# A change to a kernel

A Trainium2 kernel in Tile for eight cores. Each change is traced through the code before it is run; then its result is given, and at the end why.

## The inputs

From the reference program:

~~~python
kernel_name = 'mk_xattn_seq_d2_seqx_r2_84c247'
~~~

The reference program's inputs, by name, type and shape, before any split over the cores:

~~~text
x: bfloat16 [8, 224, 512]
ctx_1024: bfloat16 [8, 750, 512]
L0_xattn_W_qkv: bfloat16 [1536, 512]
L0_xattn_b_qkv: bfloat16 [1536]
L0_xattn_W_o: bfloat16 [512, 512]
L0_xattn_b_o: bfloat16 [512]
L0_xattn_ln_gamma: bfloat16 [512]
L0_xattn_ln_beta: bfloat16 [512]
L1_xattn_Wq: bfloat16 [512, 512]
L1_xattn_bq: bfloat16 [512]
L1_xattn_Wk: bfloat16 [512, 512]
L1_xattn_bk: bfloat16 [512]
L1_xattn_Wv: bfloat16 [512, 512]
L1_xattn_bv: bfloat16 [512]
L1_xattn_Wo: bfloat16 [512, 512]
L1_xattn_bo: bfloat16 [512]
L1_xattn_gamma: bfloat16 [512]
L1_xattn_beta: bfloat16 [512]
~~~

## The kernel

This version passes the check below.

~~~python
import concourse.tile as tile
import concourse.bass as bass
from concourse import mybir
from concourse.libnrt import PhysicalAddress
from concourse.masks import make_identity
from concourse.replica_groups import get_dma_mask_from_physical, logical_to_physical_core_id
def input_shard_spec():
    a = ("core_a", "core_b", "hbm")
    return {"x": (a, None, None), "ctx_1024": (a, None, None)}
KVN = [128, 128, 128, 128, 128, 110]
HALVES = [(0, 128), (128, 96)]
GROUPS = [(0, 1, 4, 5), (2, 3, 6, 7), (8, 9, 12, 13), (10, 11, 14, 15)]
SCALE = 1.0 / (32.0 ** 0.5)
def kernel(tc, ins, outs):
    nc = tc.nc
    bf = mybir.dt.bfloat16
    f32 = mybir.dt.float32
    AF = mybir.ActivationFunctionType
    ALU = mybir.AluOpType
    out = outs[0]
    import contextlib
    with contextlib.ExitStack() as es:
        sb = es.enter_context(tc.tile_pool(name="sbp", bufs=1))
        wk = es.enter_context(tc.tile_pool(name="wkp", bufs=2))
        ps_s = es.enter_context(tc.tile_pool(name="ps_s", bufs=2, space=bass.MemoryType.PSUM))
        ps_a = es.enter_context(tc.tile_pool(name="ps_a", bufs=1, space=bass.MemoryType.PSUM))
        ps_c = es.enter_context(tc.tile_pool(name="ps_c", bufs=1, space=bass.MemoryType.PSUM))
        ps_m = es.enter_context(tc.tile_pool(name="ps_m", bufs=2, space=bass.MemoryType.PSUM))
        ident = sb.tile([128, 128], bf, name="ident")
        make_identity(nc, ident[:])
        mhalf = sb.tile([128, 1], f32, name="mhalf")
        nc.gpsimd.memset(mhalf[:], -0.5)
        ctx_n = sb.tile([128, 6, 512], bf, name="ctx_n")
        x_n = sb.tile([128, 2, 512], bf, name="x_n")
        cx = ins["ctx_1024"]
        qkv = ins["L0_xattn_W_qkv"]
        c5 = cx[0, 0:640, :].rearrange("(k p) d -> p k d", p=128)
        wkn = sb.tile([128, 2, 512], bf, name="wkn")
        wqn = sb.tile([128, 2, 512], bf, name="wqn")
        wk_src = qkv[512:1024, :].rearrange("(t p) i -> p t i", p=128)
        wq_src = qkv[0:512, :].rearrange("(t p) i -> p t i", p=128)
        nc.sync.dma_start(out=wkn[:, 0, :], in_=wk_src[:, 0, :])
        nc.sync.dma_start(out=ctx_n[:, 0:2, :], in_=c5[:, 0:2, :])
        nc.sync.dma_start(out=ctx_n[:, 2:4, :], in_=c5[:, 2:4, :])
        nc.sync.dma_start(out=wqn[:, 0, :], in_=wq_src[:, 0, :])
        nc.sync.dma_start(out=x_n[:, 0, :], in_=ins["x"][0, 0:128, :])
        nc.sync.dma_start(out=ctx_n[:, 4, :], in_=c5[:, 4, :])
        nc.sync.dma_start(out=ctx_n[:110, 5, :], in_=cx[0, 640:750, :])
        nc.sync.dma_start(out=wkn[:, 1, :], in_=wk_src[:, 1, :])
        nc.sync.dma_start(out=x_n[:96, 1, :], in_=ins["x"][0, 128:224, :])
        nc.sync.dma_start(out=wqn[:, 1, :], in_=wq_src[:, 1, :])
        biasA_n = sb.tile([12, 128], bf, name="biasA_n")
        biasB_n = sb.tile([20, 128], bf, name="biasB_n")
        def row(ap):
            return ap.rearrange("(t p) -> t p", p=128)
        nc.gpsimd.dma_start(out=biasA_n[:], in_=row(ins["L0_xattn_b_qkv"][:]))
        for i, nm in enumerate(["L1_xattn_bq", "L1_xattn_bk", "L0_xattn_ln_gamma", "L0_xattn_ln_beta", "L1_xattn_bv"]):
            nc.gpsimd.dma_start(out=biasB_n[4 * i:4 * i + 4, :], in_=row(ins[nm][:]))
        BQ = [0, 12]
        BK = [4, 16]
        G0, B0 = 20, 24
        BV = [8, 28]
        WT = {}
        def loadw(nm, ap):
            t = sb.tile([128, 4, 512], bf, name="wt_" + nm)
            nc.sync.dma_start_transpose(out=t[:], in_=ap)
            WT[nm] = t
        WT["k0"] = sb.tile([128, 4, 512], bf, name="wt_k0")
        WT["q0"] = sb.tile([128, 4, 512], bf, name="wt_q0")
        def bcast(nm, ap, eng=None):
            t = sb.tile([128, 512], bf, name=nm)
            (eng or nc.sync).dma_start(out=t[:], in_=ap.partition_broadcast(128))
            return t
        loadw("v0", qkv[1024:1536, :])
        nc.sync.dma_start_transpose(out=WT["k0"][:, :, 256:512], in_=qkv[768:1024, :])
        nc.sync.dma_start_transpose(out=WT["q0"][:, :, 256:512], in_=qkv[256:512, :])
        loadw("k1", ins["L1_xattn_Wk"][:, :])
        loadw("o0", ins["L0_xattn_W_o"][:, :])
        bob = [bcast("bob0", ins["L0_xattn_b_o"][:])]
        loadw("q1", ins["L1_xattn_Wq"][:, :])
        loadw("v1", ins["L1_xattn_Wv"][:, :])
        bob.append(bcast("bob1", ins["L1_xattn_bo"][:]))
        gb0 = bcast("gb0", ins["L0_xattn_ln_gamma"][:])
        bb0 = bcast("bb0", ins["L0_xattn_ln_beta"][:])
        loadw("o1", ins["L1_xattn_Wo"][:, :])
        gb1 = bcast("gb1", ins["L1_xattn_gamma"][:])
        bb1 = bcast("bb1", ins["L1_xattn_beta"][:])
        P = []
        for i in range(24):
            t = sb.tile([128, 2, 4, 128], bf, name=f"P{i}")
            if i >= 12:
                nc.gpsimd.memset(t[:, :, :, 96:128], 0.0)
            P.append(t)
        pcount = [0]
        ctxT = sb.tile([128, 4, 768], bf, name="ctxT")
        xT = sb.tile([128, 4, 224], bf, name="xT")
        x1T = sb.tile([128, 4, 224], bf, name="x1T")
        biasT = sb.tile([128, 32], f32, name="biasT")
        KT = [sb.tile([128, 4, 768], bf, name=f"KT{l}") for l in range(2)]
        QT = [sb.tile([128, 4, 224], bf, name=f"QT{l}") for l in range(2)]
        V = [sb.tile([128, 6, 16, 33], bf, name=f"V{l}") for l in range(2)]
        for l in range(2):
            nc.gpsimd.memset(KT[l][:, :, 750:768], 0.0)
            nc.gpsimd.memset(V[l][:, :, :, 32:33], 1.0)
        def T(dst_ps, src, n):
            nc.tensor.transpose(dst_ps, src, ident[:n, :n])
        TAGS = {"m": ps_m, "s": ps_s, "c": ps_c, "av": ps_a}
        def pro_ps(tag):
            return TAGS[tag].tile([128, 4, 128], bf, name="ptr", tag=tag)
        def evac(dst, src, eng):
            if eng == 0:
                nc.vector.tensor_copy(dst, src)
            else:
                nc.scalar.copy(dst, src)
        def tr_ctx(k, eng, tag):
            n = KVN[k]
            pt = pro_ps(tag)
            for j in range(4):
                T(pt[:, j, :n], ctx_n[:n, k, j * 128:(j + 1) * 128], n)
            evac(ctxT[:, :, k * 128:k * 128 + n], pt[:, :, :n], eng)
        def tr_x(hf, eng, tag):
            q0, qn = HALVES[hf]
            pt = pro_ps(tag)
            for j in range(4):
                T(pt[:, j, :qn], x_n[:qn, hf, j * 128:(j + 1) * 128], qn)
            evac(xT[:, :, q0:q0 + qn], pt[:, :, :qn], eng)
        def tr_w(nm, src, t, eng, tag):
            pt = pro_ps(tag)
            for j in range(4):
                T(pt[:, j, :], src[:, t, j * 128:(j + 1) * 128], 128)
            evac(WT[nm][:, :, t * 128:(t + 1) * 128], pt[:], eng)
        def tr_bias(src, n, off, tag="c"):
            pt = TAGS[tag].tile([128, 20], bf, name="ptb", tag=tag)
            T(pt[:, :n], src[:, :], n)
            nc.vector.tensor_copy(biasT[:, off:off + n], pt[:, :n])
        KC = [(0, 512), (512, 238)]
        KC = [(0, 512), (512, 238), (0, 256), (256, 256)]
        def kproj(l, t, c, act=False):
            c0, cn = KC[c]
            pk = ps_m.tile([128, 512], f32, name="pk", tag="m")
            for j in range(4):
                nc.tensor.matmul(pk[:, :cn], WT[f"k{l}"][:, j, t * 128:(t + 1) * 128],
                                 ctxT[:, j, c0:c0 + cn], start=(j == 0), stop=(j == 3))
            bias = biasT[:, BK[l] + t:BK[l] + t + 1]
            if act:
                nc.scalar.activation(KT[l][:, t, c0:c0 + cn], pk[:, :cn], AF.Identity, bias=bias)
            else:
                nc.vector.tensor_scalar(KT[l][:, t, c0:c0 + cn], pk[:, :cn], bias, None, op0=ALU.add)
        def vproj(l, k, act=False):
            n = KVN[k]
            pv = ps_m.tile([128, 16, 32], f32, name="pv", tag="m")
            for j in range(4):
                nc.tensor.matmul(pv[:n], ctxT[:, j, k * 128:k * 128 + n], WT[f"v{l}"][:, j, :],
                                 start=(j == 0), stop=(j == 3))
            if act:
                nc.scalar.copy(V[l][:n, k, :, 0:32], pv[:n])
            else:
                nc.vector.tensor_copy(V[l][:n, k, :, 0:32], pv[:n])
        def qproj0(t, q0=0, q1=224, tag="c"):
            pq = TAGS[tag].tile([128, 224], f32, name="pq", tag=tag)
            for j in range(4):
                nc.tensor.matmul(pq[:, :q1 - q0], WT["q0"][:, j, t * 128:(t + 1) * 128], xT[:, j, q0:q1],
                                 start=(j == 0), stop=(j == 3))
            nc.vector.tensor_scalar(QT[0][:, t, q0:q1], pq[:, :q1 - q0], biasT[:, BQ[0] + t:BQ[0] + t + 1], None, op0=ALU.add)
        def qproj1(hf):
            q0, qn = HALVES[hf]
            pq = ps_c.tile([128, 4, 128], f32, name="pq1", tag="c")
            for t in range(4):
                for j in range(4):
                    nc.tensor.matmul(pq[:, t, :qn], WT["q1"][:, j, t * 128:(t + 1) * 128],
                                     x1T[:, j, q0:q0 + qn], start=(j == 0), stop=(j == 3))
            nc.vector.tensor_tensor(QT[1][:, :, q0:q0 + qn], pq[:, :, :qn],
                                    biasT[:, BQ[1]:BQ[1] + 4].unsqueeze(2).to_broadcast([128, 4, qn]), op=ALU.add)
        dens = sb.tile([128, 2, 2, 2, 8], f32, name="dens")
        res = {}
        pows = {}
        xr = {}
        ctxT_o = {(l, hf): sb.tile([128, 4, 128], bf, name=f"co{l}{hf}") for l in range(2) for hf in range(2)}
        STEPS = [(l, hf, sg, kind) for l in range(2) for hf in range(2) for sg in range(2) for kind in (0, 2, 1)]
        loc = {}
        def scores(i, parts):
            l, hf, sg, kind = STEPS[i]
            q0, qn = HALVES[hf]
            ss = {p: ps_s.tile([128, 2, 4, 128], f32, name=f"s{p}", tag="s") for p in parts}
            pp = {p: P[(2 * i + p) % len(P)] for p in parts}
            if kind < 2:
                seq = [(2 * sg + kind, k, k) for k in range(4)]
            else:
                seq = [(2 * sg + r, 4 + e, 2 * r + e) for r in range(2) for e in range(2)]
            for t, k, slot in seq:
                for g in range(4):
                    p = g // 2
                    if p not in parts:
                        continue
                    nc.tensor.matmul(ss[p][:, g % 2, slot, :qn], KT[l][32 * g:32 * g + 32, t, k * 128:(k + 1) * 128],
                                     QT[l][32 * g:32 * g + 32, t, q0:q0 + qn], start=True, stop=True,
                                     tile_position=(32 * g, 0))
                    loc[l, hf, 4 * t + g, k] = (pp[p], g % 2, slot)
            for p in parts:
                nc.scalar.activation(pp[p][:, :, :, :qn], ss[p][:, :, :, :qn], AF.Exp, scale=SCALE)
        avt = {}
        KORD = [[0, 1, 2, 3, 4, 5], [4, 5, 0, 1, 2, 3]]
        def av_part(l, hf, t, first, last, tag="av"):
            if first:
                avt[l, hf] = TAGS[tag].tile([128, 8, 33], f32, name="av", tag=tag)
            av = avt[l, hf]
            for h in range(4 * t, 4 * t + 4):
                for i, k in enumerate(KORD[t % 2]):
                    p, b, slot = loc[l, hf, h, k]
                    n = KVN[k]
                    nc.tensor.matmul(av[:, h % 8, :], p[:n, b, slot, :], V[l][:n, k, h, :], start=(i == 0), stop=(i == 5))
            if last:
                q0, qn = HALVES[hf]
                a = 0 if not first or t % 2 == 0 else 4
                z = 4 * (t % 2) + 4
                d = dens[:qn, l, hf, t // 2, a:z]
                nc.vector.reciprocal(d, av[:qn, a:z, 32])
                cn = wk.tile([128, 8, 32], bf, name="cn", tag="cn")
                nc.vector.tensor_tensor(cn[:qn, a:z], av[:qn, a:z, 0:32], d.unsqueeze(2).to_broadcast([qn, z - a, 32]), op=ALU.mult)
                cnt[l, hf, t] = (cn, [(2 * (t // 2) + x, x) for x in range(a // 4, z // 4)])
        cnt = {}
        def tc_part(l, hf, t):
            q0, qn = HALVES[hf]
            cn, js = cnt[l, hf, t]
            pool, tag = (ps_m, "m") if l == 1 and hf == 1 else (ps_c, "c")
            pt = pool.tile([128, 2, 128], bf, name="ptc", tag=tag)
            cf = cn[:].rearrange("p h d -> p (h d)")
            for i, (j, x) in enumerate(js):
                T(pt[:, i, :qn], cf[:qn, x * 128:(x + 1) * 128], qn)
            j0, jn = js[0][0], len(js)
            nc.vector.tensor_tensor(ctxT_o[l, hf][:, j0:j0 + jn, :qn], pt[:, :jn, :qn],
                                    biasT[:, BV[l] + j0:BV[l] + j0 + jn].unsqueeze(2).to_broadcast([128, jn, qn]), op=ALU.add)
        pot = {}
        def po_part(l, hf, js):
            q0, qn = HALVES[hf]
            if (l, hf) not in pot:
                pot[l, hf] = ps_c.tile([128, 512], f32, name="po", tag="c")
                if (l, hf) == (1, 1):
                    for i, part in enumerate(xr[1, 1]):
                        nc.tensor.matmul(pot[l, hf][:qn], ident[:qn, :qn], part[:qn], start=(i == 0), stop=False)
            po = pot[l, hf]
            for j in js:
                nc.tensor.matmul(po[:qn], ctxT_o[l, hf][:, j, :qn], WT[f"o{l}"][:, j, :],
                                 start=(j == 0 and (l, hf) != (1, 1)), stop=(j == 3))
            if not js:
                return
            if js[-1] == 3:
                ln_part(l, hf)
        lnx = {}
        def ln_part(l, hf):
            q0, qn = HALVES[hf]
            po = pot[l, hf]
            if (l, hf) == (1, 1):
                y = po
            else:
                y = wk.tile([128, 512], f32, name="y", tag="y")
                nc.vector.tensor_tensor(y[:qn], po[:qn], xr[l, hf][:qn], op=ALU.add)
            st = wk.tile([128, 6], f32, name="st", tag="st")
            nc.vector.bn_stats(st[:qn], y[:qn])
            mv = wk.tile([128, 2], f32, name="mv", tag="mv")
            nc.vector.bn_aggr(mv[:qn], st[:qn])
            ve = wk.tile([128, 1], f32, name="ve", tag="ve")
            nc.vector.tensor_scalar_add(ve[:qn], mv[:qn, 1:2], 1e-5)
            rs = wk.tile([128, 1], f32, name="rs", tag="rs")
            pows[l, hf] = nc.gpsimd.tensor_tensor(rs[:qn], ve[:qn], mhalf[:qn], op=ALU.pow)
            if l == 0:
                xh = wk.tile([128, 512], bf, name="xh", tag="xh")
                nc.vector.tensor_scalar(xh[:qn], y[:qn], mv[:qn, 0:1], rs[:qn], op0=ALU.subtract, op1=ALU.mult)
                lnx[hf] = xh
            else:
                yo = sb.tile([128, 512], bf, name=f"yo{hf}")
                tt = wk.tile([128, 512], f32, name="tt", tag="tt")
                if hf == 0:
                    nc.gpsimd.tensor_scalar(tt[:qn], y[:qn], mv[:qn, 0:1], rs[:qn], op0=ALU.subtract, op1=ALU.mult)
                    nc.gpsimd.tensor_tensor(tt[:qn], tt[:qn], gb1[:qn], op=ALU.mult)
                    nc.gpsimd.tensor_tensor(yo[:qn], tt[:qn], bb1[:qn], op=ALU.add)
                    res[hf] = yo
                    return
                for c in (slice(0, 256), slice(256, 512)):
                    nc.vector.scalar_tensor_tensor(tt[:qn, c], y[:qn, c], mv[:qn, 0:1], gb1[:qn, c], op0=ALU.subtract, op1=ALU.mult)
                for c in (slice(0, 256), slice(256, 512)):
                    nc.vector.scalar_tensor_tensor(yo[:qn, c], tt[:qn, c], rs[:qn], bb1[:qn, c], op0=ALU.mult, op1=ALU.add)
                res[hf] = yo
        def tx_part(hf, tag="av"):
            q0, qn = HALVES[hf]
            xh = lnx[hf]
            pt = TAGS[tag].tile([128, 4, 128], bf, name="ptx", tag=tag)
            for j in range(4):
                T(pt[:, j, :qn], xh[:qn, j * 128:(j + 1) * 128], qn)
            for j in range(4):
                nc.vector.tensor_scalar(x1T[:, j, q0:q0 + qn], pt[:, j, :qn], biasT[:, G0 + j:G0 + j + 1],
                                        biasT[:, B0 + j:B0 + j + 1], op0=ALU.mult, op1=ALU.add)
            t = sb.tile([128, 512], f32, name=f"xr1_{hf}")
            nc.gpsimd.tensor_tensor(t[:qn], xh[:qn], gb0[:qn], op=ALU.mult)
            nc.gpsimd.tensor_tensor(t[:qn], t[:qn], bb0b[:qn], op=ALU.add)
            xr[1, hf] = t
            if hf == 1:
                hi = sb.tile([128, 512], bf, name="xhi")
                lo = sb.tile([128, 512], bf, name="xlo")
                nc.gpsimd.tensor_copy(hi[:qn], t[:qn])
                nc.gpsimd.tensor_tensor(lo[:qn], t[:qn], hi[:qn], op=ALU.subtract)
                xr[1, hf] = (hi, lo)
        warm = sb.tile([128, 128], bf, name="warm")
        nc.vector.memset(warm[:], 0.5)
        wps = ps_a.tile([128, 128], f32, name="wps", tag="av")
        for hf, (q0, qn) in enumerate(HALVES):
            t = sb.tile([128, 512], f32, name=f"xr0_{hf}")
            nc.gpsimd.tensor_tensor(t[:qn], x_n[:qn, hf, :], bob[0][:qn], op=ALU.add)
            xr[0, hf] = t
        bb0b = sb.tile([128, 512], f32, name="bb0b")
        nc.gpsimd.tensor_tensor(bb0b[:], bb0[:], bob[1][:], op=ALU.add)
        S = lambda i: scores(i, (0, 1))
        S0 = lambda i: scores(i, (0,))
        S1 = lambda i: scores(i, (1,))
        AV = lambda l, hf, t: av_part(l, hf, t, t % 2 == 0, t % 2 == 1)
        K, VV, Q, TC, PO, TX, Q1 = kproj, vproj, qproj0, tc_part, po_part, tx_part, qproj1
        ALL = [0, 1, 2, 3]
        with tc.manual_schedule(engines={mybir.EngineType.PE}):
            def W(n, tag="m"):
                for _ in range(n):
                    wt = TAGS[tag].tile([128, 512], f32, name="wt", tag=tag)
                    nc.tensor.matmul(wt[:], ident[:], ctxT[:, 0, 0:512], start=True, stop=True)
            def H():
                wt = ps_m.tile([128, 512], f32, name="wt", tag="m")
                nc.tensor.matmul(wt[:, :256], ident[:], ctxT[:, 0, 0:256], start=True, stop=True)
            for _ in range(18):
                nc.tensor.matmul(wps[:], warm[:], warm[:], start=True, stop=True)
            tr_w("k0", wkn, 0, 0, "m")
            tr_ctx(0, 1, "s")
            tr_ctx(1, 0, "s")
            tr_bias(biasA_n, 12, 0, "m")
            tr_ctx(2, 1, "c")
            tr_ctx(3, 0, "av")
            K(0, 0, 2)
            tr_w("q0", wqn, 0, 1, "m")
            tr_x(0, 0, "s")
            K(0, 0, 3, True)
            Q(0, 0, 128, "c")
            tr_ctx(4, 1, "av")
            tr_ctx(5, 0, "m")
            S(0)
            tr_w("k0", wkn, 1, 0, "av")
            K(0, 0, 1); tr_x(1, 0, "c"); K(0, 1, 1); tr_w("q0", wqn, 1, 0, "av"); Q(0, 128, 224, "c"); VV(0, 0, True); Q(1); K(0, 1, 0)
            S(1)
            tr_bias(biasB_n, 20, 12); VV(0, 1, True); K(0, 2, 0)
            S(2)
            Q(2); VV(0, 2, True); K(0, 2, 1)
            S(3)
            K(0, 3, 1); Q(3); VV(0, 3, True)
            S(4)
            K(0, 3, 0); VV(0, 4, True)
            S(5)
            VV(0, 5, True); K(1, 0, 0)
            S(6)
            AV(0, 0, 0); AV(0, 0, 1); K(1, 0, 1)
            S(7)
            AV(0, 0, 2); TC(0, 0, 1); AV(0, 0, 3); K(1, 1, 0, True); TC(0, 0, 3)
            S(8)
            K(1, 1, 1, True); PO(0, 0, ALL)
            S(9)
            AV(0, 1, 0); K(1, 2, 0, True); AV(0, 1, 1); K(1, 2, 1, True)
            S(10)
            VV(1, 0); TX(0); K(1, 3, 0, True)
            S(11)
            TC(0, 1, 1); Q1(0); AV(0, 1, 2)
            S(12)
            AV(0, 1, 3); VV(1, 1)
            S(13)
            TC(0, 1, 3); VV(1, 2); PO(0, 1, ALL)
            S(14)
            VV(1, 3, True); K(1, 3, 1, True)
            S(15)
            VV(1, 4, True); VV(1, 5, True); TX(1, "m")
            S(16)
            AV(1, 0, 0); Q1(1)
            S(17)
            AV(1, 0, 1); av_part(1, 0, 2, True, False, "m")
            S0(18); H(); S1(18); av_part(1, 0, 3, False, True)
            S0(19); TC(1, 0, 1); H(); S1(19); H(); TC(1, 0, 3)
            S0(20); H(); S1(20); PO(1, 0, ALL)
            S0(21); AV(1, 1, 0); S1(21); H()
            S0(22); AV(1, 1, 1); S1(22); H(); H()
            S0(23); TC(1, 1, 1); av_part(1, 1, 2, True, True, "m"); S1(23); PO(1, 1, []); PO(1, 1, [0, 1])
            av_part(1, 1, 3, True, True)
            TC(1, 1, 2); W(2, "s")
            TC(1, 1, 3); PO(1, 1, [2]); W(1, "s")
            PO(1, 1, [3])
        ev = [sb.tile([128, 7, 512], bf, name=f"ev{hf}") for hf in range(2)]
        EV = [ev[0][:], ev[1][:96]]
        with tc.collective(replica_groups=[list(range(8))], shared_outs=EV, sems=2) as cc:
            for sig in cc.barrier_signals:
                tc.add_manual_dep(sig, pows[1, 0].ins.name, mybir.DependencyInfo(mybir.DependencyClass.NoSync, mybir.DependencyReason.DATA), reason="late")
            for hf, (q0, qn) in enumerate(HALVES):
                recv = cc.sems[hf]
                for arm in tc.SwitchCoreId([mybir.EngineType.Pool, mybir.EngineType.SP], n=128):
                    rank = arm.logical % 8
                    base = arm.logical - rank
                    root = logical_to_physical_core_id(base, arm.node_id_4)
                    if rank:
                        pa = PhysicalAddress.from_phys(root, node_id=arm.node_id_4)
                        mask = get_dma_mask_from_physical(arm.pa.phys, root)
                        cc.remote_dma(ev[hf][:qn, rank - 1, :], res[hf][:qn], remote_sem=recv,
                                      pid=pa.pnc, routing_id=pa.rid, dma_engine_mask=mask)
                    else:
                        inc = sum(bin(get_dma_mask_from_physical(
                            logical_to_physical_core_id(base + r, arm.node_id_4), root)).count("1") for r in range(1, 8))
                        if hf == 0:
                            cc.wait_entry_barrier(synchronizes=EV)
                        cc.wait_inc(recv, inc, acquire=[EV[hf]])
                        nc.sync.dma_start(out=out[0, q0:q0 + qn, :], in_=res[hf][:qn])
                        nc.sync.dma_start(out=out[1:8, q0:q0 + qn, :].rearrange("b p f -> p b f"), in_=ev[hf][:qn])
~~~

## The check

Each version is built for the chip and then run in the instruction-level simulator with its race detector on. The run must end, and the outputs must be finite and agree with the reference within bounds. A version can fail by a data race, a semaphore race, a deadlock, NaN or inf, wrong values, a read of memory that it has not written, or a refusal by the build. The simulator fills memory that was never written with NaN and refuses most reads of bytes that still belong to an earlier tile. Tile gives a tile its slot at its first write; tiles of one tag take their slots in the order in which the code first writes them, while other ready work may be reordered; a deadlock over slots is found when the kernel is built.

## Change 1, to the kernel above

~~~diff
--- before.py
+++ after.py
@@ -172,6 +172,12 @@
             nc.vector.tensor_tensor(QT[1][:, :, q0:q0 + qn], pq[:, :, :qn],
                                     biasT[:, BQ[1]:BQ[1] + 4].unsqueeze(2).to_broadcast([128, 4, qn]), op=ALU.add)
         dens = sb.tile([128, 2, 2, 2, 8], f32, name="dens")
+        nc.gpsimd.memset(dens[:], 1.0)
+        ones = sb.tile([128, 1], f32, name="ones")
+        nc.gpsimd.memset(ones[:], 1.0)
+        xr1 = [sb.tile([128, 512], f32, name=f"xr1_{hf}") for hf in range(2)]
+        xhl = [sb.tile([128, 512], bf, name=n) for n in ("xhi", "xlo")]
+        yo_t = [sb.tile([128, 512], bf, name=f"yo{hf}") for hf in range(2)]
         res = {}
         pows = {}
         xr = {}
@@ -210,14 +216,14 @@
                     n = KVN[k]
                     nc.tensor.matmul(av[:, h % 8, :], p[:n, b, slot, :], V[l][:n, k, h, :], start=(i == 0), stop=(i == 5))
             if last:
-                q0, qn = HALVES[hf]
-                a = 0 if not first or t % 2 == 0 else 4
-                z = 4 * (t % 2) + 4
-                d = dens[:qn, l, hf, t // 2, a:z]
-                nc.vector.reciprocal(d, av[:qn, a:z, 32])
-                cn = wk.tile([128, 8, 32], bf, name="cn", tag="cn")
-                nc.vector.tensor_tensor(cn[:qn, a:z], av[:qn, a:z, 0:32], d.unsqueeze(2).to_broadcast([qn, z - a, 32]), op=ALU.mult)
-                cnt[l, hf, t] = (cn, [(2 * (t // 2) + x, x) for x in range(a // 4, z // 4)])
+                normalise(l, hf, t, av, 0 if not first or t % 2 == 0 else 4, 4 * (t % 2) + 4)
+        def normalise(l, hf, t, av, a, z):
+            q0, qn = HALVES[hf]
+            d = dens[:qn, l, hf, t // 2, a:z]
+            nc.vector.reciprocal(d, av[:qn, a:z, 32])
+            cn = wk.tile([128, 8, 32], bf, name="cn", tag="cn")
+            nc.vector.tensor_tensor(cn[:qn, a:z], av[:qn, a:z, 0:32], d.unsqueeze(2).to_broadcast([qn, z - a, 32]), op=ALU.mult)
+            cnt[l, hf, t] = (cn, [(2 * (t // 2) + x, x) for x in range(a // 4, z // 4)])
         cnt = {}
         def tc_part(l, hf, t):
             q0, qn = HALVES[hf]
@@ -233,19 +239,22 @@
         pot = {}
         def po_part(l, hf, js):
             q0, qn = HALVES[hf]
-            if (l, hf) not in pot:
-                pot[l, hf] = ps_c.tile([128, 512], f32, name="po", tag="c")
-                if (l, hf) == (1, 1):
-                    for i, part in enumerate(xr[1, 1]):
-                        nc.tensor.matmul(pot[l, hf][:qn], ident[:qn, :qn], part[:qn], start=(i == 0), stop=False)
+            if not js or js[0] == 0:
+                if (l, hf) != (1, 1) or not js:
+                    pot[l, hf] = ps_c.tile([128, 512], f32, name="po", tag="c")
+                if not js:
+                    seed_po()
+                    return
             po = pot[l, hf]
             for j in js:
                 nc.tensor.matmul(po[:qn], ctxT_o[l, hf][:, j, :qn], WT[f"o{l}"][:, j, :],
                                  start=(j == 0 and (l, hf) != (1, 1)), stop=(j == 3))
-            if not js:
-                return
-            if js[-1] == 3:
+            if js[-1] == 3 and (l, hf) != (1, 1):
                 ln_part(l, hf)
+        def seed_po():
+            qn = HALVES[1][1]
+            for i, part in enumerate(xhl):
+                nc.tensor.matmul(pot[1, 1][:qn], ident[:qn, :qn], part[:qn], start=(i == 0), stop=False)
         lnx = {}
         def ln_part(l, hf):
             q0, qn = HALVES[hf]
@@ -268,7 +277,7 @@
                 nc.vector.tensor_scalar(xh[:qn], y[:qn], mv[:qn, 0:1], rs[:qn], op0=ALU.subtract, op1=ALU.mult)
                 lnx[hf] = xh
             else:
-                yo = sb.tile([128, 512], bf, name=f"yo{hf}")
+                yo = yo_t[hf]
                 tt = wk.tile([128, 512], f32, name="tt", tag="tt")
                 if hf == 0:
                     nc.gpsimd.tensor_scalar(tt[:qn], y[:qn], mv[:qn, 0:1], rs[:qn], op0=ALU.subtract, op1=ALU.mult)
@@ -281,6 +290,42 @@
                 for c in (slice(0, 256), slice(256, 512)):
                     nc.vector.scalar_tensor_tensor(yo[:qn, c], tt[:qn, c], rs[:qn], bb1[:qn, c], op0=ALU.mult, op1=ALU.add)
                 res[hf] = yo
+        def exact_softmax():
+            for l in range(2):
+                for hf, (q0, qn) in enumerate(HALVES):
+                    if l == 1:
+                        qproj1(hf)
+                    for hb in range(2):
+                        av = ps_a.tile([128, 8, 33], f32, name="fav", tag="av")
+                        for h in range(8 * hb, 8 * hb + 8):
+                            t, g = h // 4, h % 4
+                            sc = ps_s.tile([128, 2, 512], f32, name="fs", tag="s")
+                            for c in range(2):
+                                nc.tensor.matmul(sc[:qn, c, :375], QT[l][32 * g:32 * g + 32, t, q0:q0 + qn],
+                                                 KT[l][32 * g:32 * g + 32, t, c * 375:(c + 1) * 375], start=True, stop=True,
+                                                 tile_position=(32 * g, 0))
+                            nm = wk.tile([128, 1], f32, name="nm", tag="nm")
+                            nc.vector.reduce_max(nm[:qn], sc[:qn, :, :375], axis=mybir.AxisListType.XY)
+                            nc.vector.tensor_scalar(nm[:qn], nm[:qn], -SCALE, None, op0=ALU.mult)
+                            pq = wk.tile([128, 2, 375], bf, name="fp", tag="fp")
+                            nc.scalar.activation(pq[:qn], sc[:qn, :, :375], AF.Exp, scale=SCALE, bias=nm[:qn])
+                            pf = pq[:].rearrange("p c k -> p (c k)")
+                            pt = ps_m.tile([128, 6, 128], bf, name="fpt", tag="m")
+                            pT = wk.tile([128, 6, 128], bf, name="fpT", tag="fpT")
+                            for k in range(6):
+                                T(pt[:KVN[k], k, :qn], pf[:qn, k * 128:k * 128 + KVN[k]], qn)
+                            nc.vector.tensor_copy(pT[:, 0:5, :qn], pt[:, 0:5, :qn])
+                            nc.vector.tensor_copy(pT[:110, 5, :qn], pt[:110, 5, :qn])
+                            for k in range(6):
+                                nc.tensor.matmul(av[:qn, h % 8, :], pT[:KVN[k], k, :qn], V[l][:KVN[k], k, h, :],
+                                                 start=(k == 0), stop=(k == 5))
+                        normalise(l, hf, 2 * hb + 1, av, 0, 8)
+                        tc_part(l, hf, 2 * hb + 1)
+                    if (l, hf) == (1, 1):
+                        seed_po()
+                    po_part(l, hf, [0, 1, 2, 3])
+                    if l == 0:
+                        tx_part(hf)
         def tx_part(hf, tag="av"):
             q0, qn = HALVES[hf]
             xh = lnx[hf]
@@ -290,13 +335,12 @@
             for j in range(4):
                 nc.vector.tensor_scalar(x1T[:, j, q0:q0 + qn], pt[:, j, :qn], biasT[:, G0 + j:G0 + j + 1],
                                         biasT[:, B0 + j:B0 + j + 1], op0=ALU.mult, op1=ALU.add)
-            t = sb.tile([128, 512], f32, name=f"xr1_{hf}")
+            t = xr1[hf]
             nc.gpsimd.tensor_tensor(t[:qn], xh[:qn], gb0[:qn], op=ALU.mult)
             nc.gpsimd.tensor_tensor(t[:qn], t[:qn], bb0b[:qn], op=ALU.add)
             xr[1, hf] = t
             if hf == 1:
-                hi = sb.tile([128, 512], bf, name="xhi")
-                lo = sb.tile([128, 512], bf, name="xlo")
+                hi, lo = xhl
                 nc.gpsimd.tensor_copy(hi[:qn], t[:qn])
                 nc.gpsimd.tensor_tensor(lo[:qn], t[:qn], hi[:qn], op=ALU.subtract)
                 xr[1, hf] = (hi, lo)
@@ -387,9 +431,22 @@
             PO(1, 1, [3])
         ev = [sb.tile([128, 7, 512], bf, name=f"ev{hf}") for hf in range(2)]
         EV = [ev[0][:], ev[1][:96]]
+        okt = sb.tile([128, 64], f32, name="okt")
+        okc = sb.tile([128, 1], f32, name="okc")
+        flag = sb.tile([1, 1], mybir.dt.int32, name="flag")
+        dv = dens[:].rearrange("p a b c d -> p (a b c d)")
+        nc.vector.tensor_scalar(okt[:], dv, 1e15, None, op0=ALU.is_le)
+        nc.vector.scalar_tensor_tensor(okt[:], dv, 1e-25, okt[:], op0=ALU.is_ge, op1=ALU.mult, accum_out=okc[:])
+        pf = ps_a.tile([1, 1], f32, name="pflag", tag="av")
+        nc.tensor.matmul(pf[:], ones[:], okc[:], start=True, stop=True)
+        nc.vector.tensor_scalar(flag[:], pf[:], 8191.5, None, op0=ALU.is_lt)
         with tc.collective(replica_groups=[list(range(8))], shared_outs=EV, sems=2) as cc:
             for sig in cc.barrier_signals:
                 tc.add_manual_dep(sig, pows[1, 0].ins.name, mybir.DependencyInfo(mybir.DependencyClass.NoSync, mybir.DependencyReason.DATA), reason="late")
+            unsafe = nc.values_load(flag[0:1, 0:1], min_val=0, max_val=1)
+            with tc.If(unsafe > 0):
+                exact_softmax()
+            ln_part(1, 1)
             for hf, (q0, qn) in enumerate(HALVES):
                 recv = cc.sems[hf]
                 for arm in tc.SwitchCoreId([mybir.EngineType.Pool, mybir.EngineType.SP], n=128):
~~~

### Trace

1. Hunks in order.
- `dens` gets a memset to 1.0. `ones`, `xr1`, `xhl` and `yo_t` are made early in pool `sb`.
- `av_part`: the tail moves into `normalise(l, hf, t, av, a, z)`; it touches tag `av`, `dens` and `cn`.
- `po_part`: allocation is now by `js`; `seed_po` is split out; `ln_part` no longer runs for (1, 1). It touches tag `c` of `ps_c`.
- `ln_part` takes `yo_t[hf]`.
- New `exact_softmax`: tags `av`, `s`, `m`, `c`, and new SBUF tags `nm`, `fp`, `fpT`.
- `tx_part` uses `xr1` and `xhl`.
- Tail: `okt`, `okc`, `flag`, PSUM tile `pf` on tag `av`, `values_load`, `tc.If`, and then `ln_part(1, 1)` after the If.

2. `dens` and the check. Is every byte of `dv` written? `memset(dens[:], 1.0)` covers 2·2·2·8 = 64 columns on 128 partitions. `reciprocal` then overwrites rows 0..127 for hf 0 and 0..95 for hf 1. Rows 96..127 of hf 1 keep 1.0, which lies between 1e-25 and 1e15. If `accum_out` sums, each partition gives 64 and the matmul with `ones` gives 128·64 = 8192, so `is_lt` 8191.5 gives 0. The printed lines do not show how the accumulator combines; any smaller count would only select the exact branch.

3. `pf` operands. lhsT `ones` is [128, 1] and rhs `okc` is [128, 1], both fp32 in SBUF; the output is [1, 1] fp32 in one bank. `flag` is written by VectorE from PSUM into SBUF as int32. These are legal. The `av` slot (bufs=1) was last used by `av_part(1, 1, 3, True, True)`, whose reads in `normalise` come earlier in the code, so the slot comes free.

4. `normalise` in the main path. For `av_part(1, 1, 2, True, True, "m")`: t % 2 = 0 gives a = 0, z = 4. For t = 3 with first true: a = 4, z = 8. For the normal pair, first false gives a = 0, z = 8. These equal the former values. `cnt` is bound before any call, so the closure resolves.

5. `po_part` in the main path. `PO(0, 0, ALL)`: js[0] is 0, so a new tile is made on `c`, four matmuls run, and then `ln_part`. `PO(1, 1, [])`: `not js` is true and the inner condition holds through `not js`, so `pot[1, 1]` is allocated and `seed_po` issues two matmuls, hi with start=True and lo with start=False. `PO(1, 1, [0, 1])`: the outer test is true, but the inner one is false and js is non-empty, so no new tile. `[2]` and `[3]` continue on it. `xhl` was written by `TX(1, "m")` before this. The values of the main path stand.

6. Who reads `pot[1, 1]` last? Previously `ln_part` ran inside `PO(1, 1, [3])`. Now `js[-1] == 3 and (l, hf) != (1, 1)` skips it, and `ln_part(1, 1)` stands after `with tc.If(unsafe > 0): exact_softmax()`. In it `y = po`, so `bn_stats` and both `scalar_tensor_tensor` calls read the PSUM tile there. The tile therefore keeps its slot of tag `c` from the first `seed_po` until after the If.

7. How many slots has tag `c`? `ps_c = es.enter_context(tc.tile_pool(name="ps_c", bufs=1, ...))`: one. Does `exact_softmax` write another tile of that tag while `pot[1, 1]` is live? Run it by hand, first trip l = 0, hf = 0, hb = 0:
- `fav` takes `av`. It is the next tile after `pf`, whose reader `flag` is done, so it is free.
- Eight heads take `fs` (tag `s`, 2 slots of 2 banks) and `fpt` (tag `m`, 2 slots). Earlier users are finished.
- `normalise(0, 0, 1, av, 0, 8)` fills `cnt[0, 0, 1]`.
- `tc_part(0, 0, 1)`: `pool, tag = (ps_m, "m") if l == 1 and hf == 1 else (ps_c, "c")`. With l = 0 this is `ps_c`, tag `c`. The transpose into `ptc` is its first write and needs the only slot.

8. Can that slot be given up before? Its holder is `pot[1, 1]`, with accessors still to come: `seed_po()` inside the same branch at (1, 1), the four `po` matmuls of `po_part(1, 1, [0, 1, 2, 3])`, and `ln_part(1, 1)` after the branch. All follow `ptc` in code order, and `ln_part(1, 1)` depends on the If's own writes to `pot[1, 1]`. A release depends on every accessor, so `ptc` waits for the release, the release waits for accessors behind the branch, and the branch cannot finish without `ptc`. That is a cycle over one slot.

9. Could the branch allocate its own `po` for (1, 1), so that the old one ends earlier? `(l, hf) != (1, 1) or not js` is false with js = [0, 1, 2, 3], so the old tile is reused. Even so, the release would have to precede `ptc` at (0, 0). Later users on the same tag add the same demand: the later `ptc` tiles with (l, hf) other than (1, 1), the `po` of (0, 0), (0, 1) and (1, 0), and `pq1` from `qproj1(0)` and `qproj1(1)`.

10. Does a flag of 0 at run time avoid it? The Python body of the `with tc.If` always emits these instructions, and slots are assigned at build. The data cannot skip the allocation.

11. Remaining places, briefly. `fs` is [128, 2, 512] fp32, 2 banks, the same as `s0`; PSUM totals 4 + 1 + 1 + 2 = 8 banks. Each score matmul writes 375 columns in one bank. `fpt` rows for k = 5 are written to 110 and copied to 110, so no unwritten row is read. `fp` columns 0..749 are all written for qn rows. The added SBUF is about 1500·2 + 1536·2 + a few hundred bytes; the total stays well below the limit. `bias=nm` is an fp32 [P, 1] operand, legal for ScalarE.

12. Order against the collective. `ln_part(1, 1)` sets `res[1]` before the loop over `HALVES`, so the names resolve. `yo_t[0]` is one tile in both paths, which the early allocation secures. `pows[1, 0]` read for the manual dependency is the main path's pow. None of these is a fault met before the slot cycle.

13. Weighing. The check's arithmetic, the main path and the new operands close. The slot cycle on tag `c` with bufs=1 is certain on every schedule: `pot[1, 1]` lives across a branch whose `ptc`, `po` and `pq1` tiles need the same slot. The forecast is a deadlock found at build.

Verdict before the run: it deadlocks (chance of passing: 4 in 100).

### Result

The version deadlocked.

~~~text
concourse.bass_interp.DeadlockException: Deadlock detected!
Tile ptc_1843 (needed by I-1844, InstMatmult from kernel.py::106) is waiting for a slot of tag 'c' of pool 'ps_c' (bufs=1); all of that tag's slots are held by po_1571.
Tile fpT_2133 (needed by I-2140, InstTensorCopy from kernel.py::317) is waiting for a slot of tag 'fpT' (without tag= or offset=, a tile's tag is its name) of pool 'wkp' (bufs=2); all of that tag's slots are held by fpT_2085, fpT_2109.
Tile fpt_2180 (needed by I-2182, InstMatmult from kernel.py::106) is waiting for a slot of tag 'm' of pool 'ps_m' (bufs=2); all of that tag's slots are held by fpt_2132, fpt_2156.
Tile fs_2276 (needed by I-2277, InstMatmult from kernel.py::304) is waiting for a slot of tag 's' of pool 'ps_s' (bufs=2); all of that tag's slots are held by fs_2220, fs_2244.
Tile fp_2226 (needed by I-2227, InstActivation from kernel.py::311) is waiting for a slot of tag 'fp' (without tag= or offset=, a tile's tag is its name) of pool 'wkp' (bufs=2); all of that tag's slots are held by fp_2178, fp_2202.
If the tiles on a line above must be live at the same time, raise bufs= for their tag or give some of them another tag.
Core 0, ins I-1845, InstMatmult from kernel.py::106 deadlocked waiting for instruction I-1844, InstMatmult from kernel.py::106 to start in instruction I-1845
Core 0, ins I-1846, InstTensorTensor from kernel.py::237 deadlocked waiting for instruction I-1844, InstMatmult from kernel.py::106 to complete in instruction I-1846
Core 0, ins I-1846, InstTensorTensor from kernel.py::237 deadlocked waiting for instruction I-1845, InstMatmult from kernel.py::106 to complete in instruction I-1846
Core 0, ins I-2044, InstMatmult from kernel.py::106 deadlocked waiting for instruction I-1844, InstMatmult from kernel.py::106 to start in instruction I-2044
Core 0, ins I-2048, InstMatmult from kernel.py::250 deadlocked waiting for instruction I-18
~~~

## Trying a fix

Steps 6 to 9 found it: `po_1571`, the main path's `pot[1, 1]`, holds the one slot of tag `c` until `ln_part(1, 1)`, so `ptc_1843`, needed by I-1844, cannot start. The sum can cross the branch in SBUF, with a fresh `po` inside it.

~~~diff
--- before.py
+++ after.py
@@ -179,4 +179,5 @@
         xhl = [sb.tile([128, 512], bf, name=n) for n in ("xhi", "xlo")]
         yo_t = [sb.tile([128, 512], bf, name=f"yo{hf}") for hf in range(2)]
+        ylast = sb.tile([128, 512], f32, name="ylast")
         res = {}
         pows = {}
@@ -250,6 +251,9 @@
                 nc.tensor.matmul(po[:qn], ctxT_o[l, hf][:, j, :qn], WT[f"o{l}"][:, j, :],
                                  start=(j == 0 and (l, hf) != (1, 1)), stop=(j == 3))
-            if js[-1] == 3 and (l, hf) != (1, 1):
-                ln_part(l, hf)
+            if js[-1] == 3:
+                if (l, hf) == (1, 1):
+                    nc.vector.tensor_copy(ylast[:qn], po[:qn])
+                else:
+                    ln_part(l, hf)
         def seed_po():
             qn = HALVES[1][1]
@@ -261,5 +265,5 @@
             po = pot[l, hf]
             if (l, hf) == (1, 1):
-                y = po
+                y = ylast
             else:
                 y = wk.tile([128, 512], f32, name="y", tag="y")
@@ -323,5 +327,5 @@
                         tc_part(l, hf, 2 * hb + 1)
                     if (l, hf) == (1, 1):
-                        seed_po()
+                        po_part(l, hf, [])
                     po_part(l, hf, [0, 1, 2, 3])
                     if l == 0:
~~~

The fp32 copy into `ylast` ends each `po` before the next tile of tag `c`; inside the branch `ptc`, `po` and `pq1` then follow one another, each with its reader before the next first write. The new tile adds 2 KiB per partition to roughly 186 KiB, under 208. The remaining risk is a fault hidden so far, in the register load or the branch inside the collective, since the first run stopped at slot assignment. Chance of passing: 77 in 100.

The patched version passed the check.

The pass confirms the slot cycle as the blocker and that `ylast` across the branch, with a fresh `po` inside it, removes it; the patched version was not run on a chip. The other four slot lines of the message followed from that cycle: the patch leaves those tags and their `bufs` as they were, and the version builds. The patch cures the fault for the check and keeps the branch. It gives up reading the last sum straight from PSUM, at one more VectorE copy on the main path and one in the branch. Giving the branch's `c` tiles tag `m` might be another way. "ends each `po`" is false: the copy ends the (1, 1) tiles, `ln_part` the others.

## Why change 1 failed

A tag's slot passes to the next tile only after every accessor of its holder, and the tiles that a branch writes need their slots at build whichever way the flag goes. With `bufs=1`, a tile first written before the branch and read after it by an instruction that depends on the branch's own writes therefore excludes any other tile of its tag inside it. Before the change `ln_part(1, 1)` ran inside `PO(1, 1, [3])`, and no tile of tag `c` followed.

On a chip. The build stops while the instructions are being ordered, so no program exists and nothing reaches a chip.

The trace in hindsight. The forecast before the first run was right, and steps 7 and 8 decided it. Steps 9 and 10 also hold.

Step 6 is false in a detail: "both `scalar_tensor_tensor` calls read the PSUM tile". Four are issued from two loops; only the two of the first loop read `y`, and the second loop reads `tt`. The conclusion stands on the first loop and `bn_stats`.

Step 2 left the accumulator's combining rule open, and neither result settles it, since the output can be right with either branch taken. Step 11's "well below the limit" rested on no sum, but the patched version fits with one more tile of 2 KiB per partition. No second fault appeared.

To carry over. When a tile's last reader moves behind a newly added block, list every tile the block first writes under that tile's tag and compare with `bufs`; helpers reused inside the block bring their old tags with them.
